# Six-layer causal linear-attention decoder with differential cross-attention and adaptive feed-forward mixing

A Trainium2 kernel in Tile, and a series of changes to it. Each change is traced through the code, then its result is given.

Each of eight batches passes through six decoder layers, split into the generator stages `stage_q`, `stage_s`, `stage_w` and `stage_f`, and then through `stage_p`, a differential cross-attention made of four units a batch (32 in all) and three `stage_ff` cycles. `run_tasks` advances these generators from a heap of task times, so the heap decides the order in which the instructions are written; `us(x)` is x / 25 of a task time. Activations stay in `xr[b]` up to the `stage_ff` cycles, the layer weights are split into high and low F32R parts, and most working tiles come from tagged slots in SBUF and the eight PSUM banks (four `q`, two `h`, one `o`, one `av`). Data and slot dependences are tracked per tile, and `follow` adds order-only edges among the TensorE instructions, the table activations and the DMAs issued through `send`.

## The kernel

This version passes the check below.

~~~python
import heapq
from contextlib import ExitStack
import concourse.bass as bass
import concourse.tile as tile
from concourse import mybir
from concourse.masks import make_identity
from concourse._compat import with_exitstack
F32 = mybir.dt.float32
F32R = mybir.dt.float32r
BF16 = mybir.dt.bfloat16
I32 = mybir.dt.int32
AF = mybir.ActivationFunctionType
ALU = mybir.AluOpType
AX = mybir.AxisListType
PSUM = bass.MemoryType.PSUM
DRAM = bass.MemoryType.DRAM
NB = 8
NLAY = 6
P = 128
TABLE = True
ORD = True
F_Q = 0.125
WB = 4
WR = 4
LAG = 1
HHB = 3
GROUPS = ((0, 1, 2, 3, 4, 5, 6, 7),)
G = 1 / 16
T_S = 11 * G
T_W = 24.5 * G
T_F = 34 * G
Q_T = (2 * G, 3 * G, 4 * G, 5 * G, 6 * G, 7 * G, 7.6 * G, 8.2 * G, 8.8 * G)
S_T = (0.0, 2 * G, 5.5 * G, 4 * G, 7.5 * G)
S_E = 0.9 * G
S_F = (10.5 * G, 11.1 * G, G)
U_O = (1.5, 2.0, 2.4)
U_B0 = 10.0
UH = 7.4
U_P2 = 30.0
U_SET = 49.0
U_DMA = (11.0, 14.0, 1.0)
U_XO = 6.0
U_FF = 9.5
U_SLOW = 4
SD = 8
U_DT = 0.5
P_L = 1.35
X_O = (8.0, 16.0, 18.5)
U_V = 26.0
FFP = 3.1
F_O = (1.45, 2.0, 2.85, 7.6, 11.4, 14.5)
W_T = (3 * G, 4.5 * G, 5.5 * G, 8 * G)
F_P = 0.16
W_P = 1
M_W = 1
M_F = 1
M_V = 0
M_L = 11
TAIL = True
W_A = (0.03, 0.06)
T_U = (0.8, 1.0)
T_FF = 1.0
NOW = [0.0]
T_UU = 49.0
T_END = 50.7
def run_tasks(tasks):
    heap = [(t0, n, t0, ln, mk, None) for n, (t0, ln, mk) in enumerate(tasks)]
    heapq.heapify(heap)
    while heap:
        t, n, t0, ln, mk, g = heapq.heappop(heap)
        NOW[0] = t
        if g is None:
            g = mk()
            if g is None:
                continue
        try:
            f = next(g)
        except StopIteration:
            continue
        heapq.heappush(heap, (t0 + ln * f, n, t0, ln, mk, g))
@with_exitstack
def decoder_kernel(ctx: ExitStack, tc: tile.TileContext, A, out, nlay=NLAY, groups=GROUPS):
    nc = tc.nc
    pe, act, dve, pool, sp = nc.tensor, nc.scalar, nc.vector, nc.gpsimd, nc.sync
    cpool = ctx.enter_context(tc.tile_pool(name="const", bufs=1))
    sbp = ctx.enter_context(tc.tile_pool(name="sb", bufs=1))
    psp = ctx.enter_context(tc.tile_pool(name="ps", bufs=1, space=PSUM))
    drp = ctx.enter_context(tc.tile_pool(name="dr", bufs=1, space=DRAM))
    def C(name, shape, dt=F32):
        return cpool.tile(list(shape), dt, name=name)
    def S(tag, shape, dt=F32, bufs=1):
        return sbp.tile(list(shape), dt, tag=tag, name=tag, bufs=bufs)
    def T2(tag, bufs, dt=F32):
        return S(tag, [P, 2, 256], dt, bufs)
    PSB = {"q": 4, "h": 2, "o": 1, "av": 1}
    def PS(tag="q"):
        return psp.tile([P, 2, 256], F32, tag=tag, name="p_" + tag, bufs=PSB[tag])
    def half(t):
        return slice(t * P, (t + 1) * P)
    last_op = {}
    def follow(key, ins):
        if key in last_op:
            tc.add_manual_dep(ins.ins, last_op[key].name,
                              mybir.DependencyInfo(mybir.DependencyClass.NoSync, mybir.DependencyReason.DATA), reason="order")
        last_op[key] = ins.ins
    def table_op(ins):
        if TABLE:
            follow("table", ins)
    def mm(o, **kw):
        ins = pe.matmul(o, **kw)
        if ORD:
            follow("pe", ins)
    def tp(*a):
        ins = pe.transpose(*a)
        if ORD:
            follow("pe", ins)
    def mm3(o, w, x, start=True, stop=True, late="x"):
        order = [[(wh, xh) for (wh, wl), (xh, xl) in zip(w, x)],
                 [(wl, xh) if late == "x" else (wh, xl) for (wh, wl), (xh, xl) in zip(w, x)],
                 [(wh, xl) if late == "x" else (wl, xh) for (wh, wl), (xh, xl) in zip(w, x)]]
        order = sum(order, [])
        for i, (l, r) in enumerate(order):
            mm(o, lhsT=l, rhs=r, start=start and i == 0, stop=stop and i == len(order) - 1)
    xr = [C(f"xr{b}", [P, 2, 256]) for b in range(NB)]
    x_in = A["x"].rearrange("b (t p) d -> b p t d", p=P)
    out_v = out.rearrange("b (t p) d -> b p t d", p=P)
    sp.dma_start(out=xr[groups[0][0]], in_=x_in[groups[0][0]])
    ident = C("ident", [P, P])
    make_identity(nc, ident)
    maskT = C("maskT", [P, P])
    pool.memset(maskT, 1.0)
    pool.affine_select(maskT, maskT, [[-1, P]], ALU.is_ge, 0.0, base=0, channel_multiplier=1)
    maskT4 = maskT.unsqueeze(1).to_broadcast([P, 4, P])
    eo = C("eo", [P, 2])
    dve.tensor_reduce(eo, ident.rearrange("p (g e d) -> p e g d", e=2, d=16), AX.XY, ALU.add)
    epc = C("epc", [P, 1])
    dve.tensor_reduce(epc, ident.rearrange("p (c r) -> p c r", r=32)[:, :, 16:17], AX.XY, ALU.add)
    dve.tensor_scalar(epc, epc, 1e-6, None, ALU.mult)
    npass = nlay * len(groups)
    W = {}
    raws = {}
    def wload(kind, w, j=0):
        if w >= npass:
            return
        l = w % nlay
        r = T2("wraw", WR)
        if kind in "qkvo":
            sp.dma_start(out=r, in_=A["L0_attn_W" + kind][l].rearrange("(k p) n -> p k n", p=P))
        elif kind == "1":
            sp.dma_start(out=r, in_=A["L0_attn_W1"][l].rearrange("(k p) (j n) -> j p k n", p=P, n=256)[j])
        else:
            sp.dma_start(out=r, in_=A["L0_attn_W2"][l].rearrange("(j k p) n -> j p k n", p=P, k=2)[j])
        raws[kind, w, j] = r
    seq = [("q", 0), ("k", 0), ("v", 0), ("o", 0), ("1", 0)]
    for j in range(1, 4):
        seq += [("1", j), ("2", j - 1)]
    seq += [("2", 3)]
    nload = [0]
    def wnext(n):
        for _ in range(n):
            if nload[0] < npass * len(seq):
                kind, j = seq[nload[0] % len(seq)]
                wload(kind, nload[0] // len(seq), j)
                nload[0] += 1
    def wprep(kind, w, j=0):
        if w >= npass:
            return
        i = w * len(seq) + seq.index((kind, j))
        if i > 0:
            wnext(i + WR - nload[0])
        r = raws.pop((kind, w, j))
        tag = {"1": "w1", "2": "w2"}.get(kind, "wa")
        h = T2(tag + "h", WB, F32R)
        lo = T2(tag + "l", WB, F32R)
        dve.tensor_copy(h, r)
        (dve if w else pool).tensor_tensor(lo, r, h, ALU.subtract)
        W[kind, w, j] = (h, lo)
    bqk1 = C("bqk1", [P, 2, NLAY, 2])
    one = C("one", [P, 1])
    dve.memset(one, 1.0)
    mhalf = C("mhalf", [P, 2])
    dve.memset(mhalf, -0.5)
    bcol = C("bcol", [P, 72])
    rowd = drp.tile([18, 256], F32, name="rowd")
    def prep_biases():
        qkraw = T2("hf", 3).rearrange("p a b -> p (a b)")[0:24, 0:P]
        sp.dma_start(out=qkraw[0:12], in_=A["L0_attn_bq"].rearrange("l (c p) -> (l c) p", p=P))
        sp.dma_start(out=qkraw[12:24], in_=A["L0_attn_bk"].rearrange("l (c p) -> (l c) p", p=P))
        pt = PS()
        tp(pt[:, 0, 0:24], qkraw, ident[0:24, 0:24])
        dve.tensor_scalar(bqk1.rearrange("p a l c -> p (a l c)"), pt[:, 0, 0:24], 1.0, None, ALU.add)
        craw = T2("hf", 3).rearrange("p a b -> p (a b)")[0:72, 0:P]
        sp.dma_start(out=craw[0:48], in_=A["L0_attn_b1"].rearrange("l (c p) -> (l c) p", p=P))
        sp.dma_start(out=craw[48:60], in_=A["L0_attn_b2"].rearrange("l (c p) -> (l c) p", p=P))
        sp.dma_start(out=craw[60:72], in_=A["L0_attn_bo"].rearrange("l (c p) -> (l c) p", p=P))
        pt = PS()
        tp(pt[:, 0, 0:72], craw, ident[0:72, 0:72])
        dve.tensor_copy(bcol[:, 0:48], pt[:, 0, 0:48])
        dve.tensor_scalar(bcol[:, 48:72], pt[:, 0, 48:72], -1.0, None, ALU.mult)
        ra = T2("hf", 3)[0:18, 0, :]
        rb = T2("hf", 3)[0:18, 0, :]
        pool.memset(rb, 0.0)
        sp.dma_start(out=ra[0:6], in_=A["L0_attn_bv"])
        sp.dma_start(out=ra[6:12], in_=A["L0_attn_bo"])
        sp.dma_start(out=ra[12:18], in_=A["L0_attn_b2"])
        sp.dma_start(out=rb[7:12], in_=A["L0_attn_be2"][0:5])
        sp.dma_start(out=rb[12:18], in_=A["L0_attn_be1"])
        dve.tensor_tensor(ra, ra, rb, ALU.add)
        sp.dma_start(out=rowd, in_=ra)
    gb = {}
    def rload(which, w):
        if w < npass:
            t = S("row" + which, [P, 256], bufs=1)
            sp.dma_start(out=t, in_=rowd[6 * "vof".index(which) + w % nlay].unsqueeze(0).to_broadcast([P, 256]))
            gb[which, w] = t.unsqueeze(1).to_broadcast([P, 2, 256])
    def gload(which, w):
        if w < npass:
            l = w % nlay
            t = S("gb" + which, [P, 256], bufs=1)
            sp.dma_start(out=t, in_=A["L0_attn_g" + which][l].unsqueeze(0).to_broadcast([P, 256]))
            gb[which, w] = t.unsqueeze(1).to_broadcast([P, 2, 256])
    def b1col(l, f):
        return bcol[:, l * 8 + f:l * 8 + f + 1]
    def b2col(l, c):
        return bcol[:, 48 + l * 2 + c:49 + l * 2 + c]
    def bocol(l, c):
        return bcol[:, 60 + l * 2 + c:61 + l * 2 + c]
    def rstd_of(var, n, eng=None):
        e = eng or dve
        v = S("nv", [P, 32], bufs=2)[:, 0:n]
        if n == 2:
            z = S("nz", [P, 32], bufs=3)[:, 0:n]
            pool.tensor_scalar(v, var, 1e-5, 1.0, ALU.add, ALU.mult)
            pool.tensor_tensor(z, v, mhalf, ALU.pow)
            return z
        t = S("nt", [P, 32], bufs=2)[:, 0:n]
        z = S("nz", [P, 32], bufs=3)[:, 0:n]
        dve.tensor_scalar(v, var, 1e-5, None, ALU.add)
        dve.tensor_scalar(t.bitcast(I32), v.bitcast(I32), 1, None, ALU.logical_shift_right)
        dve.tensor_scalar(z.bitcast(I32), t.bitcast(I32), -1, 0x5F3759DF, ALU.mult, ALU.add)
        for _ in range(3):
            e.tensor_tensor(t, z, z, ALU.mult)
            if e is dve:
                e.scalar_tensor_tensor(t, t, -0.5, v, ALU.mult, ALU.mult)
                e.scalar_tensor_tensor(z, t, 1.5, z, ALU.add, ALU.mult)
            else:
                e.tensor_tensor(t, t, v, ALU.mult)
                e.tensor_scalar(t, t, -0.5, 1.5, ALU.mult, ALU.add)
                e.tensor_tensor(z, z, t, ALU.mult)
        return z
    def moments(y):
        st = S("bst", [P, 2, 6], bufs=2)
        mv = S("bmv", [P, 2, 2], bufs=2)
        for t in range(2):
            dve.bn_stats(st[:, t, :], y[:, t, :])
        for t in range(2):
            dve.bn_aggr(mv[:, t, :], st[:, t, :])
        return mv
    def normalize(y):
        mv = moments(y)
        z = rstd_of(mv[:, :, 1], 2)
        for t in range(2):
            dve.tensor_scalar(y[:, t, :], y[:, t, :], mv[:, t, 0:1], z[:, t:t + 1], ALU.subtract, ALU.mult)
    def normalize2(y, t0, step, eng=pool):
        mv = moments(y)
        z = rstd_of(mv[:, :, 1], 2, eng)
        nb = S("nb", [P, 2], bufs=2)
        eng.tensor_scalar(nb, mv[:, :, 0], -1.0, None, ALU.mult)
        eng.tensor_tensor(nb, nb, z, ALU.mult)
        yield t0 + step
        for t in range(2):
            act.activation(y[:, t, :], y[:, t, :], AF.Identity, scale=z[:, t:t + 1], bias=nb[:, t:t + 1])
    def affine(y, g, r, mode, t0):
        if mode == 1:
            mv = moments(y)
            for t in range(2):
                dve.scalar_tensor_tensor(y[:, t, :], y[:, t, :], mv[:, t, 0:1], g[:, t, :], ALU.subtract, ALU.mult)
            z = rstd_of(mv[:, :, 1], 2)
            for t in range(2):
                if r is None:
                    dve.tensor_scalar(y[:, t, :], y[:, t, :], z[:, t:t + 1], None, ALU.mult)
                else:
                    dve.scalar_tensor_tensor(y[:, t, :], y[:, t, :], z[:, t:t + 1], r[:, t, :], ALU.mult, ALU.add)
            yield t0
            return
        if mode == 2:
            mv = moments(y)
            z = rstd_of(mv[:, :, 1], 2)
            nb = S("nb", [P, 2], bufs=2)
            dve.scalar_tensor_tensor(nb, mv[:, :, 0], -1.0, z, ALU.mult, ALU.mult)
            yield t0
            for t in range(2):
                act.activation(y[:, t, :], y[:, t, :], AF.Identity, scale=z[:, t:t + 1], bias=nb[:, t:t + 1])
        else:
            normalize(y)
            yield t0
        pool.tensor_tensor(y, y, g, ALU.mult)
        if r is not None:
            pool.tensor_tensor(y, y, r, ALU.add)
    def transposed(y, tag="q"):
        pt = PS(tag)
        for t in range(2):
            for c in range(2):
                tp(pt[:, c, half(t)], y[:, t, half(c)], ident)
        return pt
    def to_T(y, bias, tag="q"):
        pt = transposed(y, tag)
        h = T2("xTh", 2, F32R)
        lo = T2("xTl", 2, F32R)
        yield 0.02
        for c in range(2):
            act.activation(h[:, c, :], pt[:, c, :], AF.Identity, bias=bias(c))
        yield 0.05
        for c in range(2):
            dve.scalar_tensor_tensor(lo[:, c, :], pt[:, c, :], bias(c), h[:, c, :], ALU.add, ALU.subtract)
        return h, lo
    st = {}
    stq, stk = [], []
    vaug = [C(f"vaug{i}", [P, 2, 16, 17]) for i in range(3)]
    for v in vaug:
        pool.memset(v[:, :, :, 16:17], 1.0)
    av_bank = PS("av")
    dve.memset(av_bank, 0.0)
    def split3(o, x, r, eng):
        (act.copy if eng == "act" else dve.tensor_copy)(o[:, 0, :], x)
        pool.tensor_tensor(r, x, o[:, 0, :], ALU.subtract)
        dve.tensor_copy(o[:, 1, :], r)
        pool.tensor_tensor(o[:, 2, :], r, o[:, 1, :], ALU.subtract)
    def flat(t):
        return t.rearrange("p a n -> p (a n)")
    def xload(b):
        if b != groups[0][0]:
            sp.dma_start(out=xr[b], in_=x_in[b])
        pool.tensor_tensor(xr[b], xr[b], gb["o", 0], ALU.add)
    def stage_q(w, b, k, last):
        l = w % nlay
        xh, xl = yield from to_T(xr[b], lambda c: bocol(l, c))
        yield Q_T[0]
        xs = [(xh[:, c, :], xl[:, c, :]) for c in range(2)]
        q2 = S("stq", [P, 2, 2, 256], F32, 4)
        kf = T2("kf", 5)
        us_, es = (q2[:, 0], kf), []
        for a, kind in enumerate("qk"):
            wh, wl = W[kind, w, 0]
            ps = PS()
            for m in range(2):
                mm3(ps[:, m, :], [(wh[:, c, half(m)], wl[:, c, half(m)]) for c in range(2)], xs)
                act.activation(us_[a][:, m, :], ps[:, m, :], AF.Identity, bias=bqk1[:, a, l, m:m + 1])
                yield Q_T[1 + 2 * a + m]
            if last:
                wprep(kind, w + 1)
            e = T2("qe", 2)
            act.activation(e, us_[a], AF.Relu, scale=-1.0, bias=one)
            es.append(e)
        wh, wl = W["v", w, 0]
        ps = PS()
        va = vaug[k % 3]
        for t in range(2):
            mm3(ps[:, t, :], [(xh[:, c, half(t)], xl[:, c, half(t)]) for c in range(2)],
                [(wh[:, c, :], wl[:, c, :]) for c in range(2)], late="w")
            yield Q_T[5 + t]
        for a in range(2):
            table_op(act.activation(es[a], es[a], AF.Exp, scale=-1.0))
        vr = gb["v", w].rearrange("p t (h m) -> p t h m", m=16)
        dve.tensor_tensor(va[:, :, :, 0:16], ps.rearrange("p t (h m) -> p t h m", m=16), vr, ALU.add)
        if last:
            wprep("v", w + 1)
            rload("v", w + 1)
        yield Q_T[7]
        dve.tensor_tensor(es[0], es[0], us_[0], ALU.max)
        for e in range(2):
            pool.tensor_scalar(q2[:, e], es[0], eo[:, e:e + 1], 1.0, ALU.mult, ALU.mult)
        yield Q_T[8]
        dve.tensor_tensor(kf, kf, es[1], ALU.max)
        st[b] = dict(v=va, q=q2, k=kf)
    def send(o, i):
        follow("sp", sp.dma_start(out=o, in_=i))
    def fill(tq, tk, dq, dk, h):
        for j, n in ((0, 3), (1, 2), (2, 1)):
            o = slice((0, 48, 80)[j], (48, 80, 96)[j])
            send(tq[o], dq[j].rearrange("(d h) n -> d (h n)", h=h).unsqueeze(0).to_broadcast([n, 16, 2048]))
            send(tk[o], dk[0:n].rearrange("j (d h) n -> j d (h n)", h=h))
    def stage_s(w, b, k):
        d = st[b]
        va, q2, kf = d["v"], d["q"], d["k"]
        avs = S("avs", [P, 4, 256])
        o = av_bank
        def scores(o4, m, jt):
            n = 256 if jt else P
            for g in range(4):
                r = slice(32 * g, 32 * g + 32)
                mm(o4[g].rearrange("p (e n) -> p e n", e=2), lhsT=kf[r, m, half(jt)], rhs=q2[r, :, m, 0:n], start=True, stop=True)
        def av(m, a1, a0):
            for s in range(2):
                for jt in (1, 0):
                    for c in range(4):
                        g, e, n = 2 * s + c // 2, c % 2, 256 if jt else P
                        r = a1[g // 2][:, g % 2, e, :] if jt else a0[g][:, m, half(e)]
                        mm(o[32 * c:32 * c + 17, s, 0:n], lhsT=va[:, jt, 8 * m + 4 * s + c, :], rhs=r,
                           start=jt == 1, stop=jt == 0, tile_position=(0, 32 * c))
        yield S_T[0]
        ps = [PS("q") for g in range(4)]
        for m in range(2):
            scores([ps[g][:, m, :] for g in range(4)], m, 0)
        yield S_T[0] + S_E
        a0 = [T2("a1", 4) for g in range(4)]
        for g in range(4):
            dve.tensor_tensor(a0[g].rearrange("p m (e n) -> p (m e) n", e=2), ps[g].rearrange("p m (e n) -> p (m e) n", e=2), maskT4, ALU.mult)
        a1s = []
        def second(m):
            yield S_T[2 + 2 * m]
            av(m, a1s[m], a0)
            yield S_T[2 + 2 * m] + S_E
            act.activation(avs[:, 2 * m:2 * m + 2, :], o, AF.Identity, bias=epc)
        for m in range(2):
            yield S_T[1 + 2 * m]
            ps = [PS("q") for g in range(4)]
            scores([flat(p) for p in ps], m, 1)
            yield S_T[1 + 2 * m] + S_E
            a1 = [S("stk", [P, 2, 2, 256], F32, 4) for i in range(2)]
            for g in range(4):
                act.copy(a1[g // 2][:, g % 2], ps[g])
            for g in range(4):
                x = a1[g // 2][:, g % 2, :, P:256]
                pool.affine_select(x, x, [[0, 2], [-1, P]], ALU.is_ge, 0.0, base=0, channel_multiplier=1)
            a1s.append(a1)
        for m in range(2):
            yield from second(m)
        ot = T2("hf", 3)
        for t in range(2):
            yield S_F[0] + S_F[2] * t
            pt = PS("q")
            for hg in range(4):
                tp(flat(pt)[:, half(hg)], avs[:, hg, half(t)], ident)
            yield S_F[1] + S_F[2] * t
            p3 = flat(pt).rearrange("p (h n) -> p h n", n=32)
            rd = S("rd", [P, 16, 1], bufs=2)
            dve.reciprocal(rd, p3[:, :, 16:17])
            dve.tensor_tensor(ot[:, t, :].rearrange("p (h n) -> p h n", n=16), p3[:, :, 0:16], rd.to_broadcast([P, 16, 16]), ALU.mult)
        d["o"] = ot
    def stage_w(w, b, k, last):
        pt = transposed(st[b]["o"], "q")
        num = T2("num", 1, F32R)
        rb = T2("rb2", 1, F32R)
        yield W_A[0]
        act.copy(num, pt)
        yield W_A[1]
        dve.tensor_tensor(rb, pt, num, ALU.subtract)
        yield W_T[0]
        wh, wl = W["o", w, 0]
        ps = PS("h")
        for t in range(2):
            mm3(ps[:, t, :], [(num[:, c, half(t)], rb[:, c, half(t)]) for c in range(2)],
                [(wh[:, c, :], wl[:, c, :]) for c in range(2)], late="w")
            yield W_T[1 + t]
        y = xr[b]
        dve.tensor_tensor(y, ps, y, ALU.add)
        if last:
            wprep("o", w + 1)
        yield from affine(y, gb["1", w], gb["f", w], M_W, W_T[3])
        if last:
            gload("1", w + 1)
            rload("f", w + 1)
    def stage_f(w, b, k, last):
        l = w % nlay
        xh, xl = yield from to_T(xr[b], lambda c: b2col(l, c), "h")
        xs = [(xh[:, c, :], xl[:, c, :]) for c in range(2)]
        hs = {}
        order = [(1, 0), (1, 1), (1, 2), (2, 0), (1, 3), (2, 1), (2, 2), (2, 3)]
        acc = None
        for n, (kind, j) in enumerate(order):
            t0 = F_P + n * F_Q
            yield t0
            wh, wl = W[str(kind), w, j]
            if kind == 1:
                ps = PS("h")
                for m in range(2):
                    mm3(ps[:, m, :], [(wh[:, c, half(m)], wl[:, c, half(m)]) for c in range(2)], xs)
                    if m == 1 or NOW[0] < T_UU:
                        yield t0 + (0.5, 0.8)[m] * F_Q
                hf = T2("hf", 3)
                for m in range(2):
                    table_op(act.activation(hf[:, m, :], ps[:, m, :], AF.Gelu, bias=b1col(l, 2 * j + m)))
                hs[j] = hf
            else:
                if acc is None:
                    acc = PS("o")
                hh, hl = hs[j]
                for t in range(2):
                    mm3(acc[:, t, :], [(hh[:, c, half(t)], hl[:, c, half(t)]) for c in range(2)],
                        [(wh[:, c, :], wl[:, c, :]) for c in range(2)], start=j == 0 and t == 0, stop=j == 3 and t == 1, late="w")
                    yield t0 + (0.5, 0.8)[t] * F_Q
            if last:
                wprep(str(kind), w + 1, j)
            if kind == 1:
                yield t0 + 1.15 * F_Q
                hh = T2("hh", HHB, F32R)
                hl = T2("hl", HHB, F32R)
                dve.tensor_copy(hh, hf)
                (pool if M_L >> j & 1 else dve).tensor_tensor(hl, hf, hh, ALU.subtract)
                hs[j] = (hh, hl)
        yield F_P + 8 * F_Q + 0.03
        y = xr[b]
        dve.tensor_tensor(y, acc, y, ALU.add)
        yield from affine(y, gb["2", w], gb["o", w + 1] if w + 1 < npass else rowb["be2"], M_F, F_P + 8 * F_Q + 0.18)
        if last:
            gload("2", w + 1)
            rload("o", w + 2)
    XA = {}
    gain = C("gain", [P, 1])
    identb = C("identb", [P, P], BF16)
    def prep_xattn():
        sp.dma_start(out=gain, in_=A["L0_xattn_gain"].unsqueeze(0).to_broadcast([P, 1]))
        mats = ("wq1", "wk1", "wq2", "wk2", "wv")
        raw = S("xraw", [P, 2 * len(mats), 16])
        for i, mat in enumerate(mats):
            for c in range(2):
                sp.dma_start(out=raw[:, 2 * i + c, :], in_=A["L0_xattn_" + mat].rearrange("(c h) e d -> c (h e) d", c=2)[c])
        bdm = T2("px", 1).rearrange("p a b -> p (a b)")[:, 0:P]
        pool.memset(bdm, 1.0)
        bd3 = bdm.rearrange("p (h d) -> p h d", d=16)
        pool.affine_select(bd3, bd3, [[-16, 8], [0, 16]], ALU.is_ge, 0.0, base=0, channel_multiplier=1)
        pool.affine_select(bd3, bd3, [[16, 8], [0, 16]], ALU.is_ge, 0.0, base=15, channel_multiplier=-1)
        dve.tensor_copy(identb, ident)
        for v in vx:
            pool.memset(v, 0.0)
            pool.memset(v[:, :, :, 16:17], 1.0)
        yield 0.4
        mq = C("xm", [P, 2, 256])
        def block(o, i):
            dve.tensor_tensor(o.rearrange("p (h d) -> p h d", h=8), raw[:, i, :].unsqueeze(1).to_broadcast([P, 8, 16]), bd3, ALU.mult)
        for mp in range(2):
            bd = T2("fo", 2)
            for i in range(4):
                block(bd[:, i // 2, half(i % 2)], 4 * mp + i)
            yield 0.6 + 0.6 * mp
            pt = PS("q")
            for c in range(2):
                mm(pt[:, 0, half(c)], lhsT=bd[:, 0, half(c)], rhs=bd[:, 1, half(c)], start=True, stop=True)
            act.mul(mq[:, mp, :].rearrange("p (ch d h) -> p ch d h", ch=4, h=4),
                    pt[:, 0, :].rearrange("p (ch h d) -> p ch d h", ch=4, h=4), 0.25)
            yield 0.9 + 0.6 * mp
        wv = C("xwv", [P, 2, P])
        bd = T2("fo", 2)
        for c in range(2):
            block(bd[:, 0, half(c)], 8 + c)
            dve.tensor_copy(bd[:, 1, half(c)].rearrange("p (x d h) -> p x d h", x=2, h=4), bd[:, 0, half(c)].rearrange("p (x h d) -> p x d h", x=2, h=4))
        yield 1.8
        pt = PS("q")
        for c in range(2):
            tp(pt[:, 0, half(c)], bd[:, 1, half(c)], ident)
        w3 = wv.rearrange("p c (h e) -> p (c h) e", e=16)
        p3 = pt[:, 0, :].rearrange("p (h e) -> p h e", e=16)
        sm = S("osm", [P, 16], bufs=1)
        dve.tensor_reduce(sm, p3, AX.X, ALU.add)
        dve.tensor_scalar(sm, sm, 1.0 / 16, None, ALU.mult)
        dve.tensor_tensor(w3, p3, sm.unsqueeze(2).to_broadcast([P, 16, 16]), ALU.subtract)
        yield 2.0
        wo = drp.tile([P, 2, 256], F32, name="xwo")
        raw2 = T2("fo", 2)
        sp.dma_start(out=raw2, in_=A["L0_xattn_wo"].rearrange("(t p) f -> p t f", p=P))
        yield 2.3
        pt = transposed(raw2, "q")
        wt = T2("fo", 2)
        act.copy(wt, pt)
        sp.dma_start(out=wo, in_=wt)
        XA.update(m=mq, wv=wv, wo=wo)
    rowb = {}
    def prep_rows():
        for nm, src in (("be2", A["L0_attn_be2"][nlay - 1]), ("gf", A["L0_attn_gf"]), ("bf", A["L0_attn_bf"])):
            t = C("row_" + nm, [P, 256])
            sp.dma_start(out=t, in_=src.unsqueeze(0).to_broadcast([P, 256]))
            rowb[nm] = t.unsqueeze(1).to_broadcast([P, 2, 256])
    def stage_p(b):
        y = xr[b]
        x0 = T2("px", 1)
        send(x0, x_in[b])
        yield from normalize2(y, 0.0, 0.14)
        pool.tensor_tensor(x0, x0, rowb["bf"], ALU.add)
        yield 0.27
        pool.tensor_tensor(y, y, rowb["gf"], ALU.mult)
        pool.tensor_tensor(y, y, x0, ALU.add)
        yield 0.40
        yield from normalize2(y, 0.40, 0.14)
    xst = {}
    vx = [C(f"vx{i}", [P, 2, 8, 32]) for i in range(3)]
    cnt = {}
    def turn(key, n):
        cnt[key] = cnt.get(key, -1) + 1
        return cnt[key] % n
    def PU(kind):
        if kind == "v":
            return PS("av")
        if NOW[0] < T_END:
            return PS("q")
        if kind == "1":
            return PS("qqo"[turn("1", 3)])
        return PS("q" if kind == "2" else "h")
    def ET():
        return T2(*(("wraw", WR), ("a1", 4))[turn("e", 2)])
    def us(x):
        return x / 25.0
    def setup_u(b, c):
        cx = S("cx", [P, 2, P], bufs=2)
        send(cx, A["ctx_1024"].rearrange("b (t p) d -> b p t d", p=P)[b, :, :, half(c)])
        yield us(3)
        cq = S("cq", [P, 2, P], bufs=1)
        pool.tensor_copy(cq.rearrange("p t (x d h) -> p (t x) d h", x=2, h=4), cx.rearrange("p t (x h d) -> p (t x) d h", x=2, h=4))
        yield us(4.6)
        pt = PU("x")
        for t in range(2):
            tp(pt[:, 0, half(t)], xr[b][:, t, half(c)], ident)
            tp(pt[:, 1, half(t)], cq[:, t, :], ident)
        yield us(5.1)
        xc = T2("wah", WB, F32R).bitcast(F32)
        act.copy(xc, pt)
        yield us(5.9)
        kp = S("pc", [P, 3, 512], BF16, 2)[:, :, 0:256]
        dk = drp.tile([3, P, 256], BF16, tag="xk", name="xk", bufs=4)
        split3(kp, xc[:, 1, :], S("kr", [P, 256]), "act")
        ps = PU("x")
        for mp in range(2):
            mm(ps[:, mp, :], lhsT=XA["m"][:, mp, half(c)], rhs=xc[:, 0, :], start=True, stop=True)
        yield us(7.1)
        qf = T2("wal", WB, F32R).bitcast(F32)
        act.copy(qf, ps)
        yield us(7.8)
        qp = S("pc", [P, 3, 512], BF16, 2)
        dq = drp.tile([3, P, 512], BF16, tag="xq", name="xq", bufs=4)
        split3(qp, flat(qf), flat(qf), "act")
        if c == 0:
            xst[b] = {}
        va = vx[turn("vx", 3)]
        xst[b].update({c: (dk, dq, va)})
        yield us(U_DMA[0])
        send(dk.rearrange("j p n -> p j n"), kp)
        yield us(U_DMA[1])
        send(dq.rearrange("j p n -> p j n"), qp)
        yield us(U_V)
        pv = PU("x")
        for t in range(2):
            mm(pv[:, 0, half(t)], lhsT=xc[:, 1, half(t)], rhs=XA["wv"][:, c, :], start=True, stop=True)
        yield us(U_V + 0.6)
        act.copy(va[:, :, :, 0:16], pv[:, 0, :].rearrange("p (t h m) -> p t h m", t=2, m=16))
    def stage_u(b, c, hh, u):
        if u < SD:
            stq.append(S("stq" if u < 4 else "stk", [P, 8, 256], BF16, 4))
            stk.append(S("kf", [P, 4, 256], BF16, 5) if u < 5 else S("w1h", [P, 4, 256], BF16, WB))
            pool.memset(stk[u][96:98], 1.0)
        tq, tk = stq[u % SD], stk[u % SD]
        dk, dq, va = xst[b][c]
        rs = slice(64 * hh, 64 * hh + 64)
        fill(flat(tq), flat(tk), dq[:, rs], dk[:, rs], 4)
        nm = S("nm", [P, 2, 8], bufs=2)
        pend = []
        for i in range(8):
            h, s = i // 2, i % 2
            yield us(U_B0 + i * UH / 8)
            ps = PU("1")
            for mp in range(2):
                mm(ps[:, mp, :], lhsT=tq[0:96, 2 * h + mp, half(s)], rhs=tk[0:96, h, :], start=True, stop=True)
            yield us(U_B0 + i * UH / 8 + 0.45)
            dve.tensor_reduce(nm[:, s, 2 * h:2 * h + 2], ps, AX.X, ALU.max)
        t = U_B0 + UH * 7 / 8 + U_O[0]
        yield us(t)
        nx = S("nx", [P, 2, 2, 8], BF16, bufs=2)
        pool.tensor_scalar(nm, nm, -1.0, 1.0, ALU.mult, ALU.mult)
        pool.tensor_copy(nx[:, :, 0, :], nm)
        pool.tensor_tensor(nx[:, :, 1, :], nm, nx[:, :, 0, :], ALU.subtract)
        yield us(t + U_O[2])
        pt = PU("x")
        for s in range(2):
            mm(pt[0:16, 0, half(s)], lhsT=nx[:, s].rearrange("p j n -> p (j n)"), rhs=identb, start=True, stop=True)
        yield us(t + U_O[2] + 0.4)
        mx = S("mx", [16, 256], BF16, bufs=2)
        act.copy(mx, pt[0:16, 0, :])
        yield us(t + U_O[2] + 0.4 + U_DMA[2])
        send(tq[96:98], mx)
    def stage_u2(b, c, hh, u):
        tq, tk = stq[u % SD], stk[u % SD]
        if u % 4 == 0:
            xst[b]["oc"] = T2("fo", 2)
        oc = xst[b]["oc"]
        va = xst[b][c][2]
        po = PU("v")
        for mp in range(2):
            es = []
            for h in range(4):
                t = (4 * mp + h) * UH / 8
                yield us(t)
                ps = PU("2")
                for k in range(2):
                    mm(ps[:, k, :], lhsT=tk[0:98, h, half(k)], rhs=tq[0:98, 2 * h + mp, :], start=True, stop=True)
                yield us(t + 0.5)
                e = ET()
                table_op(act.activation(e, ps, AF.Exp))
                es.append(e)
            yield us(t + U_O[1])
            for k in range(2):
                for h in range(4):
                    mm(po[32 * h:32 * h + 32, mp, :], lhsT=va[:, k, 4 * hh + h, :], rhs=es[h][:, k, :],
                       start=k == 0, stop=k == 1, tile_position=(0, 32 * h))
        t += U_O[1]
        yield us(t + 1.4)
        ov = T2("qe", 2)
        act.copy(ov, po)
        yield us(t + 2.2)
        pt = PU("x")
        for mp in range(2):
            for s in range(2):
                tp(pt[:, mp, half(s)], ov[:, mp, half(s)], ident)
        yield us(t + 2.9)
        p5 = pt.rearrange("p m (s h n) -> p m s h n", s=2, h=4)
        rc = S("rc", [P, 2, 2, 4], bufs=2)
        dve.reciprocal(rc, p5[:, :, :, :, 16])
        pool.tensor_scalar(rc[:, 1], rc[:, 1], gain, 1.0, ALU.mult, ALU.mult)
        c0 = (8 * c + 4 * hh) * 16
        og = oc[:, :, c0:c0 + 64].rearrange("p s (h n) -> p s h n", h=4)
        o2 = S("o2", [P, 2, 2, 4, 16], bufs=2)
        dve.tensor_tensor(o2.rearrange("p m s h n -> p (m s) h n"), p5[:, :, :, :, 0:16].rearrange("p m s h n -> p (m s) h n"),
                          rc.rearrange("p m s h -> p (m s) h").unsqueeze(3).to_broadcast([P, 4, 4, 16]), ALU.mult)
        pool.tensor_tensor(og, o2[:, 0], o2[:, 1], ALU.subtract)
    def stage_xo(b):
        oc = xst[b]["oc"]
        vr = S("ovr", [P, 32], bufs=1)
        sq = T2("hh", HHB, F32R).bitcast(F32)
        wo = T2("hl", HHB, F32R).bitcast(F32)
        send(wo, XA["wo"])
        o3 = oc.rearrange("p t (h m) -> p (t h) m", m=16)
        act.activation(sq, oc, AF.Square)
        yield us(0.7)
        dve.tensor_reduce(vr, sq.rearrange("p t (h m) -> p (t h) m", m=16), AX.X, ALU.add)
        dve.tensor_scalar(vr, vr, 1.0 / 16, None, ALU.mult)
        z = rstd_of(vr, 32, pool)
        yield us(X_O[0])
        on = T2("hh", HHB, F32R).bitcast(F32)
        pool.tensor_tensor(on.rearrange("p t (h m) -> p (t h) m", m=16), o3, z.unsqueeze(2).to_broadcast([P, 32, 16]), ALU.mult)
        yield us(X_O[1])
        pt = PU("x")
        for t in range(2):
            for c in range(2):
                tp(pt[:, c, half(t)], on[:, t, half(c)], ident)
        oT = T2("hl", HHB, F32R).bitcast(F32)
        yield us(X_O[1] + 0.6)
        act.copy(oT, pt)
        yield us(X_O[2])
        y = xr[b]
        ps = PU("x")
        for t in range(2):
            for c in range(2):
                mm(ps[:, t, :], lhsT=oT[:, c, half(t)], rhs=wo[:, c, :], start=c == 0, stop=c == 1)
        yield us(X_O[2] + 2.0)
        dve.tensor_tensor(y, ps, y, ALU.add)
        yield from normalize2(y, us(X_O[2] + 2.0), us(3.0))
    FW = {}
    def prep_ffn():
        def keep(nm, shape, src, parts=P):
            t = C("f_" + nm, [P] + shape)
            sp.dma_start(out=t[0:parts], in_=src)
            FW[nm] = t[0:parts]
        def col(x):
            return x.unsqueeze(1)
        keep("w4", [1], A["L0_ffn_cn_w4"], 64)
        keep("g2", [64], A["L0_ffn_gc_w2"])
        keep("g3", [1], A["L0_ffn_gc_w3"], 64)
        keep("cb1", [2], A["L0_ffn_cn_b1"].rearrange("(c p) -> p c", p=P))
        keep("cb2", [1], col(A["L0_ffn_cn_b2"]))
        keep("cb3", [1], col(A["L0_ffn_cn_b3"]), 64)
        keep("gb1", [1], col(A["L0_ffn_gc_b1"]))
        keep("gb2", [1], col(A["L0_ffn_gc_b2"]), 64)
        for nm, src in (("cb4", "cn_b4"), ("gb3", "gc_b3"), ("ar", "adaptive_range")):
            keep(nm, [1], A["L0_ffn_" + src].unsqueeze(0).to_broadcast([P, 1]))
        for nm in ("cb4", "gb3"):
            dve.tensor_scalar(FW[nm], FW[nm], 0.5, None, ALU.mult)
        ars = C("f_ars", [P, 3])
        dve.tensor_scalar(ars[:, 0:1], FW["ar"], 0.3, None, ALU.mult)
        dve.tensor_scalar(ars[:, 1:2], FW["ar"], 0.7, None, ALU.mult)
        FW["ars"] = ars
    def prep_mix():
        raw = [T2("hf", 3), T2("num", 1, F32R).bitcast(F32)]
        sp.dma_start(out=raw[0], in_=A["L0_ffn_cn_w1"].rearrange("(k p) n -> p k n", p=P))
        r2 = raw[1][:, :, 0:P]
        r3 = raw[1][:, 0, P:P + 64]
        sp.dma_start(out=r2, in_=A["L0_ffn_cn_w2"].rearrange("(k p) n -> p k n", p=P))
        sp.dma_start(out=r3, in_=A["L0_ffn_cn_w3"])
        g1 = T2("px", 1)[:, :, 0:P]
        sp.dma_start(out=g1, in_=A["L0_ffn_gc_w1"].rearrange("(k p) n -> p k n", p=P))
        yield 0.3
        for t in (raw[0], g1):
            dve.tensor_scalar(t[64:P, 0, :], t[64:P, 0, :], -1.0, None, ALU.mult)
        hi, lo = T2("xTh", 2, F32R), T2("xTl", 2, F32R)
        h2, l2 = T2("xTh", 2, F32R), T2("xTl", 2, F32R)
        yield 0.4
        for h, x in ((hi, raw[0]), (h2[:, :, 0:P], r2), (h2[:, 0, P:P + 64], r3)):
            dve.tensor_copy(h, x)
        yield 0.5
        for l, h, x in ((lo, hi, raw[0]), (l2[:, :, 0:P], h2[:, :, 0:P], r2), (l2[:, 0, P:P + 64], h2[:, 0, P:P + 64], r3)):
            pool.tensor_tensor(l, x, h, ALU.subtract)
        FW.update(c1=(hi, lo), c2=(h2[:, :, 0:P], l2[:, :, 0:P]), c3=(h2[:, 0, P:P + 64], l2[:, 0, P:P + 64]), g1=g1, r2=r2, r3=r3)
    fst = {}
    def PF():
        return PS("qhqqhqo"[turn("f", 7)])
    def stage_ff(b, cyc):
        q1 = slice(64, 128)
        if cyc == 0:
            fst[b] = {"o": xr[b]}
            dve.tensor_scalar(xr[b][:, :, q1], xr[b][:, :, q1], -1.0, None, ALU.mult)
        d = fst[b]
        o = d["o"]
        yield us(1.0)
        pt = PF()
        for t in range(2):
            for c in range(2):
                tp(pt[:, c, half(t)], o[:, t, half(c)], ident)
        xh, xl = T2("wah", WB, F32R), T2("wal", WB, F32R)
        yield us(F_O[0])
        act.copy(xh, pt)
        if cyc == 2:
            pool.tensor_tensor(xr[b], xr[b], o, ALU.add)
            d["xo"] = xr[b]
        yield us(F_O[1])
        dve.tensor_tensor(xl, pt, xh, ALU.subtract)
        if cyc == 0:
            sm = S("gsum", [P, 2], bufs=2)
            dve.tensor_reduce(sm, pt, AX.X, ALU.add)
            dve.tensor_scalar(sm, sm, 1.0 / 256, None, ALU.mult)
        yield us(F_O[2])
        hf = T2("hf", 3)
        ch, cl = FW["c1"]
        ps = [PF(), PF()]
        for m in range(2):
            mm3(ps[m][:, 0, :], [(ch[:, c, half(m)], cl[:, c, half(m)]) for c in range(2)], [(xh[:, c, :], xl[:, c, :]) for c in range(2)])
            yield us(F_O[2] + 0.7 + 0.7 * m)
            table_op(act.activation(hf[:, m, :], ps[m][:, 0, :], AF.Gelu, bias=FW["cb1"][:, m:m + 1]))
        if cyc == 0:
            pg = PF()
            for c in range(2):
                mm(pg[:, 0, 0:1], lhsT=FW["g1"][:, c, :], rhs=sm[:, c:c + 1], start=c == 0, stop=c == 1)
            g1 = S("gg1", [P, 1], bufs=3)
            table_op(act.activation(g1, pg[:, 0, 0:1], AF.Gelu, bias=FW["gb1"]))
        yield us(F_O[2] + 1.9)
        if cyc < 2:
            hh, hl = T2("hh", HHB, F32R), T2("hl", HHB, F32R)
            dve.tensor_copy(hh, hf)
            pool.tensor_tensor(hl, hf, hh, ALU.subtract)
        yield us(F_O[3])
        ps = PF()
        if cyc < 2:
            ch, cl = FW["c2"]
            mm3(ps[:, 0, :], [(ch[:, c, :], cl[:, c, :]) for c in range(2)], [(hh[:, c, :], hl[:, c, :]) for c in range(2)])
        else:
            for c in range(2):
                mm(ps[:, 0, :], lhsT=FW["r2"][:, c, :], rhs=hf[:, c, :], start=c == 0, stop=c == 1)
        yield us(F_O[3] + 0.7)
        h23 = T2("a1", 4)
        h2 = h23[:, 0, :]
        table_op(act.activation(h2, ps[:, 0, :], AF.Gelu, bias=FW["cb2"]))
        if cyc == 0:
            pg = PF()
            mm(pg[0:64, 0, 0:1], lhsT=FW["g2"], rhs=g1, start=True, stop=True)
            g2 = S("gg2", [64, 1], bufs=3)
            table_op(act.activation(g2, pg[0:64, 0, 0:1], AF.Gelu, bias=FW["gb2"]))
        yield us(F_O[3] + 1.2)
        if cyc < 2:
            hs = T2("hh", HHB, F32R)
            dve.tensor_copy(hs[:, 0, :], h2)
            pool.tensor_tensor(hs[:, 1, :], h2, hs[:, 0, :], ALU.subtract)
        yield us(F_O[4])
        ps = PF()
        if cyc < 2:
            mm3(ps[0:64, 0, :], [FW["c3"]], [(hs[:, 0, :], hs[:, 1, :])])
        else:
            mm(ps[0:64, 0, :], lhsT=FW["r3"], rhs=h2, start=True, stop=True)
        yield us(F_O[4] + 0.4)
        h3 = h23[0:64, 1, :]
        table_op(act.activation(h3, ps[0:64, 0, :], AF.Gelu, bias=FW["cb3"]))
        if cyc == 0:
            pg = PF()
            mm(pg[:, 0, 0:1], lhsT=g2.to_broadcast([64, P]), rhs=FW["g3"], start=True, stop=True)
            gt = S("gt", [P, 1], bufs=2)
            table_op(act.activation(gt, pg[:, 0, 0:1], AF.Tanh, bias=FW["gb3"], scale=0.5))
            base = S("base", [P, 1], bufs=8)
            dve.scalar_tensor_tensor(base, gt, 1.0, FW["ars"][:, 1:2], ALU.add, ALU.mult)
            dve.tensor_tensor(base, base, FW["ar"], ALU.subtract)
            dve.tensor_scalar(base, base, 0.1, None, ALU.add)
            d["base"] = base
        yield us(F_O[5])
        pz = PF()
        for t in range(2):
            mm(pz[:, 0, t:t + 1], lhsT=h3[:, half(t)], rhs=FW["w4"], start=True, stop=True)
        yield us(F_O[5] + 0.2)
        cp = S("cp", [P, 4], bufs=3)
        table_op(act.activation(cp[:, 0:2], pz[:, 0, 0:2], AF.Tanh, bias=FW["cb4"], scale=0.5))
        yield us(F_O[5] + 0.5)
        dve.tensor_scalar(cp[:, 0:2], cp[:, 0:2], 1.0, FW["ars"][:, 0:1], ALU.add, ALU.mult)
        dve.tensor_scalar(cp[:, 0:2], cp[:, 0:2], d["base"], None, ALU.add)
        dve.tensor_scalar(cp[:, 2:4], cp[:, 0:2], -1.0, None, ALU.mult)
        yield us(F_O[5] + 1.0)
        base_o = o
        if cyc == 2:
            base_o = d["xo"]
        no = T2(("w1h", "w1l", "w2h", "w2l")[2 * (cyc % 2) + b // 4], WB, F32R).bitcast(F32)
        for t in range(2):
            for q in range(2):
                dve.scalar_tensor_tensor(no[:, t, half(q)], o[:, t, half(1 - q)], cp[:, 2 * q + t:2 * q + t + 1], base_o[:, t, half(q)], ALU.mult, ALU.add)
        d["o"] = no
        if cyc == 2:
            y = no
            yield us(F_O[5] + 2.2)
            dve.tensor_scalar(y[:, :, q1], y[:, :, q1], -1.0, None, ALU.mult)
            yield from normalize2(y, us(F_O[5] + 2.2), us(2.5), dve if b % 2 else pool)
            sp.dma_start(out=out_v[b], in_=y)
    tasks = []
    def hook(t, f):
        tasks.append((t, 0.0, f))
    base = 0.0
    k = 0
    ready = {}
    for gi, grp in enumerate(groups):
        n = len(grp)
        per = max(n, 4)
        for l in range(nlay):
            w = gi * nlay + l
            for i, b in enumerate(grp):
                s = base + i
                last = i == n - 1
                if l == 0 and i:
                    hook(0.4 * i, lambda b=b: xload(b))
                tasks.append((s, 1.0, lambda w=w, b=b, k=k, last=last: stage_q(w, b, k, last)))
                tasks.append((s + T_S, 1.0, lambda w=w, b=b, k=k: stage_s(w, b, k)))
                tasks.append((s + T_W, 1.0, lambda w=w, b=b, k=k, last=last: stage_w(w, b, k, last)))
                tasks.append((s + T_F, 1.0, lambda w=w, b=b, k=k, last=last: stage_f(w, b, k, last)))
                ready[b] = s + T_F + 1.6
                k += 1
            base += per
    ntask = len(tasks)
    end1 = base - per + n - 1 + T_F + 1.4
    nu = 0
    order = [b for grp in groups for b in grp]
    t_u = T_UU - 48 + 8 * nlay
    for i, b in enumerate(order):
        tasks.append((max(ready[b], t_u - us(U_SET) - P_L), 1.0, lambda b=b: stage_p(b)))
        for n in range(4):
            c, hh = n // 2, n % 2
            if hh == 0:
                tasks.append((t_u - us(U_SET), 1.0, lambda b=b, c=c: setup_u(b, c)))
            a = (b, c, hh, nu)
            tasks.append((t_u - us(U_P2), 1.0, lambda a=a: stage_u(*a)))
            tasks.append((t_u, 1.0, lambda a=a: stage_u2(*a)))
            nu += 1
            t_end = t_u
            t_u += U_DT if nu < U_SLOW else us(UH)
        tasks.append((t_end + us(UH + U_XO), 1.0, lambda b=b: stage_xo(b)))
    t_f = t_u + us(U_FF)
    tasks.append((t_f - 2.0, 1.0, prep_mix))
    for cyc in range(3):
        for i, b in enumerate(order):
            tasks.append((t_f + us(8 * cyc + i) * FFP, 1.0, lambda b=b, cyc=cyc: stage_ff(b, cyc)))
    if not TAIL:
        del tasks[ntask:]
    first_post = min(ready.values())
    hook(max(first_post - 6, 3), prep_rows)
    tasks.append((max(first_post - 6, 3), 1.0, prep_xattn))
    hook(max(first_post - 2, 5), prep_ffn)
    wnext(WR)
    wprep("q", 0)
    prep_biases()
    for kk in "kv":
        wprep(kk, 0)
    rload("o", 0)
    rload("v", 0)
    xload(groups[0][0])
    rload("f", 0)
    gload("1", 0)
    gload("2", 0)
    hook(2.9, lambda: rload("o", 1))
    def first(part):
        for kind, j in part:
            wprep(kind, 0, j)
    hook(0.7, lambda: first(seq[3:7]))
    hook(1.3, lambda: first(seq[7:]))
    run_tasks(tasks)
_INS = [
    "x", "ctx_1024",
    "L0_attn_Wq", "L0_attn_bq", "L0_attn_Wk", "L0_attn_bk", "L0_attn_Wv", "L0_attn_bv", "L0_attn_Wo", "L0_attn_bo",
    "L0_attn_g1", "L0_attn_be1", "L0_attn_W1", "L0_attn_b1", "L0_attn_W2", "L0_attn_b2", "L0_attn_g2", "L0_attn_be2",
    "L0_attn_gf", "L0_attn_bf",
    "L0_xattn_wq1", "L0_xattn_wk1", "L0_xattn_wq2", "L0_xattn_wk2", "L0_xattn_wv", "L0_xattn_wo", "L0_xattn_gain",
    "L0_ffn_cn_w1", "L0_ffn_cn_b1", "L0_ffn_cn_w2", "L0_ffn_cn_b2", "L0_ffn_cn_w3", "L0_ffn_cn_b3", "L0_ffn_cn_w4", "L0_ffn_cn_b4",
    "L0_ffn_gc_w1", "L0_ffn_gc_b1", "L0_ffn_gc_w2", "L0_ffn_gc_b2", "L0_ffn_gc_w3", "L0_ffn_gc_b3", "L0_ffn_adaptive_range",
]
def kernel(**inputs):
    import numpy as _np
    import concourse.bacc as _bacc
    from concourse.bass_utils import run_bass_kernel_spmd as _run
    nc = _bacc.Bacc("TRN2", target_bir_lowering=False, num_devices=1)
    arrays, args = {}, {}
    for name in _INS:
        a = _np.ascontiguousarray(inputs[name])
        if a.ndim == 0:
            a = a.reshape(1)
        arrays[f"in_{name}_dram"] = a
        args[name] = nc.dram_tensor(f"in_{name}_dram", a.shape, mybir.dt.from_np(a.dtype), kind="ExternalInput").ap()
    out = nc.dram_tensor("out_0_dram", (8, 256, 256), F32, kind="ExternalOutput").ap()
    with tile.TileContext(nc, schedule_with_timeline_sim=True) as tc:
        decoder_kernel(tc, args, out)
    r = _run(nc, [arrays], core_ids=[0])
    return r.results[0]["out_0_dram"]
~~~

## The check

Each version is built for the chip and then run in the instruction-level simulator with its race detector on. The run must end, and the outputs must be finite and agree with the reference within bounds. A version can fail by a data race (a PSUM bank conflict among them), a semaphore race, a deadlock, NaN or inf, wrong values, a read of memory that it has not written, or a refusal by the build. The simulator fills memory that was never written with NaN and refuses most reads of bytes that still belong to an earlier tile. Tile gives a tile its slot at its first write; tiles of one tag take their slots in the order in which the code first writes them, while other ready work may be reordered; a deadlock over slots is found when the kernel is built.

## Change 1, to the kernel above

~~~diff
--- before.py
+++ after.py
@@ -37,8 +37,9 @@
 U_B0 = 10.0
 UH = 7.4
 U_P2 = 30.0
-U_SET = 49.0
-U_DMA = (11.0, 14.0, 1.0)
+U_SET = 58.0
+U_CX = 14.0
+U_DMA = (20.0, 23.0, 1.0)
 U_XO = 6.0
 U_FF = 9.5
 U_SLOW = 4
@@ -46,7 +47,7 @@
 U_DT = 0.5
 P_L = 1.35
 X_O = (8.0, 16.0, 18.5)
-U_V = 26.0
+U_V = 35.0
 FFP = 3.1
 F_O = (1.45, 2.0, 2.85, 7.6, 11.4, 14.5)
 W_T = (3 * G, 4.5 * G, 5.5 * G, 8 * G)
@@ -603,28 +604,28 @@
     def setup_u(b, c):
         cx = S("cx", [P, 2, P], bufs=2)
         send(cx, A["ctx_1024"].rearrange("b (t p) d -> b p t d", p=P)[b, :, :, half(c)])
-        yield us(3)
+        yield us(U_CX - 4)
         cq = S("cq", [P, 2, P], bufs=1)
         pool.tensor_copy(cq.rearrange("p t (x d h) -> p (t x) d h", x=2, h=4), cx.rearrange("p t (x h d) -> p (t x) d h", x=2, h=4))
-        yield us(4.6)
+        yield us(U_CX)
         pt = PU("x")
         for t in range(2):
             tp(pt[:, 0, half(t)], xr[b][:, t, half(c)], ident)
             tp(pt[:, 1, half(t)], cq[:, t, :], ident)
-        yield us(5.1)
+        yield us(U_CX + 0.5)
         xc = T2("wah", WB, F32R).bitcast(F32)
         act.copy(xc, pt)
-        yield us(5.9)
+        yield us(U_CX + 1.3)
         kp = S("pc", [P, 3, 512], BF16, 2)[:, :, 0:256]
         dk = drp.tile([3, P, 256], BF16, tag="xk", name="xk", bufs=4)
         split3(kp, xc[:, 1, :], S("kr", [P, 256]), "act")
         ps = PU("x")
         for mp in range(2):
             mm(ps[:, mp, :], lhsT=XA["m"][:, mp, half(c)], rhs=xc[:, 0, :], start=True, stop=True)
-        yield us(7.1)
+        yield us(U_CX + 2.5)
         qf = T2("wal", WB, F32R).bitcast(F32)
         act.copy(qf, ps)
-        yield us(7.8)
+        yield us(U_CX + 3.2)
         qp = S("pc", [P, 3, 512], BF16, 2)
         dq = drp.tile([3, P, 512], BF16, tag="xq", name="xq", bufs=4)
         split3(qp, flat(qf), flat(qf), "act")
~~~

The change starts setup_u and stage_p earlier through U_SET, loads cx about nine units sooner, and moves the later setup steps by U_CX, U_DMA and U_V to keep nearly their old times. Two things are to be checked: whether each earlier cx load finds one of its two slots free at its place in the sp order, and whether stage_p has finished xr[b] before setup_u transposes it.

With `U_SET = 58.0`, setup_u starts at 46.68, 47.68, 48.476, 49.068 and then every 0.592. The cx load is written at the start, and its only reader, the `pool.tensor_copy` into cq, 0.4 later. Copy n is thus written before load n+1, and load n+2 takes a slot whose reader is already written. That copy needs the one cq slot, whose transposes come 0.56 after their start, ahead of the next copy at 0.992. The sp order follows the same writing order, so no load waits on anything placed behind it.

stage_p for the first batch starts at 49 - 2.32 - 1.35 = 45.33, and stage_f last touches that batch at 43.315; later batches leave a wider gap. The last write of xr[b], in the second `normalize2`, is written 0.54 after that start, the transposes 1.91 after it. The tracked dependence makes them wait for it.

The moved steps fit too: xc at 47.26 takes the wah slot of Wq, last read at 47.1875, and the stores at 20 and 23 precede the fill at 28.

Verdict: it passes the check.

Result: the version passed the check.

## Change 2, to the kernel above

~~~diff
--- before.py
+++ after.py
@@ -601,8 +601,8 @@
     def us(x):
         return x / 25.0
     def setup_u(b, c):
-        cx = S("cx", [P, 2, P], bufs=2)
-        send(cx, A["ctx_1024"].rearrange("b (t p) d -> b p t d", p=P)[b, :, :, half(c)])
+        cx = S("cx", [P, 2, P], bufs=1)
+        sp.dma_start(out=cx, in_=A["ctx_1024"].rearrange("b (t p) d -> b p t d", p=P)[b, :, :, half(c)])
         yield us(3)
         cq = S("cq", [P, 2, P], bufs=1)
         pool.tensor_copy(cq.rearrange("p t (x d h) -> p (t x) d h", x=2, h=4), cx.rearrange("p t (x h d) -> p (t x) d h", x=2, h=4))
@@ -616,13 +616,14 @@
         act.copy(xc, pt)
         yield us(5.9)
         kp = S("pc", [P, 3, 512], BF16, 2)[:, :, 0:256]
-        dk = drp.tile([3, P, 256], BF16, tag="xk", name="xk", bufs=4)
-        split3(kp, xc[:, 1, :], S("kr", [P, 256]), "act")
+        dk = drp.tile([3, P, 256], BF16, tag="xk", name="xk", bufs=2)
+        split3(kp, xc[:, 1, :], T2("wal", WB, F32R).bitcast(F32)[:, 0, :], "act")
+        sp.dma_start(out=dk.rearrange("j p n -> p j n"), in_=kp)
         ps = PU("x")
         for mp in range(2):
             mm(ps[:, mp, :], lhsT=XA["m"][:, mp, half(c)], rhs=xc[:, 0, :], start=True, stop=True)
         yield us(7.1)
-        qf = T2("wal", WB, F32R).bitcast(F32)
+        qf = T2("wah", WB, F32R).bitcast(F32)
         act.copy(qf, ps)
         yield us(7.8)
         qp = S("pc", [P, 3, 512], BF16, 2)
~~~

The change cuts cx to one buffer and dk to two, takes the cx load out of the sp order, adds an early store of kp, and moves the kr and qf scratch to wal and wah. Two things are to be checked: whether wah has a slot for each qf while xc and the last Wo are live, and whether both writes of dk precede every fill that reads it.

wah has four slots, held in the last layer by Wq, Wk, Wv and Wo. The last batch's stage_q reads Wq last at 47.1875 and Wk last at 47.3125. setup_u starts at 47.04, so xc is first written at 47.244 and qf at 47.324: xc takes Wq's slot and qf takes Wk's. qf is finished by `split3` at 47.352, xc by the pv matmuls at 48.08, Wo at 48.8125. Later setups start at 48.04, 48.836, 49.428 and then every 0.592, so two xc and one qf, or Wo with one of each, stay within four. The wal scratch at 47.276 finds the low part of Wq released.

dk is stored after `split3` has filled kp, and stored again with the same bytes at 11. The first fill is written at 49 - 30 = 19, so it depends on both stores. The third dk is first written at 49.072, after the first dk's last fill at 48.3; in the steady part a dk lives from 5.9 to 26.4, and the next but one begins at 35.5.

The single cx slot is read at 3, and the next load is at 14.8 or later.

Verdict: it passes the check.

Result: the version passed the check.

## Change 3, to the kernel above

~~~diff
--- before.py
+++ after.py
@@ -713,19 +713,19 @@
         p5 = pt.rearrange("p m (s h n) -> p m s h n", s=2, h=4)
         rc = S("rc", [P, 2, 2, 4], bufs=2)
         dve.reciprocal(rc, p5[:, :, :, :, 16])
-        pool.tensor_scalar(rc[:, 1], rc[:, 1], gain, 1.0, ALU.mult, ALU.mult)
+        dve.tensor_scalar(rc[:, 1], rc[:, 1], gain, None, ALU.mult)
         c0 = (8 * c + 4 * hh) * 16
         og = oc[:, :, c0:c0 + 64].rearrange("p s (h n) -> p s h n", h=4)
-        o2 = S("o2", [P, 2, 2, 4, 16], bufs=2)
-        dve.tensor_tensor(o2.rearrange("p m s h n -> p (m s) h n"), p5[:, :, :, :, 0:16].rearrange("p m s h n -> p (m s) h n"),
-                          rc.rearrange("p m s h -> p (m s) h").unsqueeze(3).to_broadcast([P, 4, 4, 16]), ALU.mult)
-        pool.tensor_tensor(og, o2[:, 0], o2[:, 1], ALU.subtract)
+        o2 = S("o2", [P, 2, 4, 16], bufs=2)
+        for mp, dst in ((0, og), (1, o2)):
+            dve.tensor_tensor(dst, p5[:, mp, :, :, 0:16], rc[:, mp].unsqueeze(3).to_broadcast([P, 2, 4, 16]), ALU.mult)
+        pool.tensor_tensor(og, og, o2, ALU.subtract)
     def stage_xo(b):
         oc = xst[b]["oc"]
         vr = S("ovr", [P, 32], bufs=1)
         sq = T2("hh", HHB, F32R).bitcast(F32)
         wo = T2("hl", HHB, F32R).bitcast(F32)
-        send(wo, XA["wo"])
+        sp.dma_start(out=wo, in_=XA["wo"])
         o3 = oc.rearrange("p t (h m) -> p (t h) m", m=16)
         act.activation(sq, oc, AF.Square)
         yield us(0.7)
@@ -949,7 +949,7 @@
             tasks.append((t_u, 1.0, lambda a=a: stage_u2(*a)))
             nu += 1
             t_end = t_u
-            t_u += U_DT if nu < U_SLOW else us(UH)
+            t_u += 1.0 if nu < U_SLOW else us(UH)
         tasks.append((t_end + us(UH + U_XO), 1.0, lambda b=b: stage_xo(b)))
     t_f = t_u + us(U_FF)
     tasks.append((t_f - 2.0, 1.0, prep_mix))
~~~

The change forms the head difference in og with two VectorE products and a smaller o2, issues the wo load outside the sp order, and spaces the first units by 1.0. Two things are to be checked: whether og holds the first product before the in-place subtraction, and whether the PSUM tags that PU picks around T_END can be granted in the pe order at the new spacing.

`for mp, dst in ((0, og), (1, o2)):` writes the first product straight into og and the second into o2, after rc[:, 1] has been scaled by gain. `pool.tensor_tensor(og, og, o2, ALU.subtract)` then reads both, and the tracked dependences hold it behind both VectorE writes. Its output and first input are the same elements, so each is read before it is replaced. Each product has one PSUM input and the subtraction has none, as the Trainium skill's PSUM page requires of VectorE and GpSimd.

The units now stand at 49, 50, 51, 52 and then every 0.296. Unit 2 writes its scores from 50.2 to 50.459, still under tag `q`. Unit 3 starts its scores at 51.2 and asks for `o` at 51.274, after stage_f's last add from acc at 50.315. The first `h` for setup_u is at 51.112, after stage_f's last `h` read at 49.885.

Every PU tile is drained by ScalarE or VectorE in its own task, into slots freed by instructions already written. No grant needs a matmul further along the pe order. The first wo load, at 52.536, follows stage_f's last `hl` read at 50.2225, and the wo matmuls depend on the load itself.

Verdict: it passes the check.

Result: the version passed the check.

## Change 4, on top of change 1

~~~diff
--- before.py
+++ after.py
@@ -714,19 +714,19 @@
         p5 = pt.rearrange("p m (s h n) -> p m s h n", s=2, h=4)
         rc = S("rc", [P, 2, 2, 4], bufs=2)
         dve.reciprocal(rc, p5[:, :, :, :, 16])
-        pool.tensor_scalar(rc[:, 1], rc[:, 1], gain, 1.0, ALU.mult, ALU.mult)
+        dve.tensor_scalar(rc[:, 1], rc[:, 1], gain, None, ALU.mult)
         c0 = (8 * c + 4 * hh) * 16
         og = oc[:, :, c0:c0 + 64].rearrange("p s (h n) -> p s h n", h=4)
-        o2 = S("o2", [P, 2, 2, 4, 16], bufs=2)
-        dve.tensor_tensor(o2.rearrange("p m s h n -> p (m s) h n"), p5[:, :, :, :, 0:16].rearrange("p m s h n -> p (m s) h n"),
-                          rc.rearrange("p m s h -> p (m s) h").unsqueeze(3).to_broadcast([P, 4, 4, 16]), ALU.mult)
-        pool.tensor_tensor(og, o2[:, 0], o2[:, 1], ALU.subtract)
+        o2 = S("o2", [P, 2, 4, 16], bufs=2)
+        for mp, dst in ((0, og), (1, o2)):
+            dve.tensor_tensor(dst, p5[:, mp, :, :, 0:16], rc[:, mp].unsqueeze(3).to_broadcast([P, 2, 4, 16]), ALU.mult)
+        pool.tensor_tensor(og, og, o2, ALU.subtract)
     def stage_xo(b):
         oc = xst[b]["oc"]
         vr = S("ovr", [P, 32], bufs=1)
         sq = T2("hh", HHB, F32R).bitcast(F32)
         wo = T2("hl", HHB, F32R).bitcast(F32)
-        send(wo, XA["wo"])
+        sp.dma_start(out=wo, in_=XA["wo"])
         o3 = oc.rearrange("p t (h m) -> p (t h) m", m=16)
         act.activation(sq, oc, AF.Square)
         yield us(0.7)
@@ -950,7 +950,7 @@
             tasks.append((t_u, 1.0, lambda a=a: stage_u2(*a)))
             nu += 1
             t_end = t_u
-            t_u += U_DT if nu < U_SLOW else us(UH)
+            t_u += 1.0 if nu < U_SLOW else us(UH)
         tasks.append((t_end + us(UH + U_XO), 1.0, lambda b=b: stage_xo(b)))
     t_f = t_u + us(U_FF)
     tasks.append((t_f - 2.0, 1.0, prep_mix))
~~~

The change builds og from two VectorE products with a smaller o2, takes the wo load out of the sp order, and widens the first unit spacing to 1.0 on the retimed setup_u. Two things are to be checked: whether setup_u, stage_u and stage_u2 still get their slots in an order the pe and sp chains allow, and whether the unchained wo load waits for its hl slot.

setup_u starts at 46.68, 48.68, 49.976 and then every 0.592; units stand at 49, 50, 51, 52 and then every 0.296, each stage_u 1.2 earlier. xc is first written at 47.26 and 49.26, after the last reads of Wq (47.1875) and Wo (48.8125). cx is copied 0.4 after its load. The two pc slots are stored by 0.92, and the next kp comes at 1.204. Unit 0's fill at 47.8 finds one q2 live among four stq slots; unit 5 takes w1h at 51.392, after the last W1 matmul at 49.785. Tag `o` is next asked for at 51.274, after acc is read at 50.315. Every release is written before the request, so the pe and sp chains, which follow the same order, close no circle.

Replacing `send` for wo drops only an order edge. The first load is written at 52.536; stage_f's last hl read is at 50.2225. wo and oT are both read at 18.5, and the next stage_xo comes 29.6 later, so stage_xo holds at most two of the three hl slots; the stage_ff tiles that overlap the last stage_xo take the third one at a time. The wo matmuls depend on the load itself.

og receives its first product on VectorE, and the tracked dependence holds the subtraction behind it.

Verdict: it passes the check.

Result: the version passed the check.

## Change 5, on top of change 1

~~~diff
--- before.py
+++ after.py
@@ -611,7 +611,7 @@
         pt = PU("x")
         for t in range(2):
             tp(pt[:, 0, half(t)], xr[b][:, t, half(c)], ident)
-            tp(pt[:, 1, half(t)], cq[:, t, :], ident)
+            tp(pt[:, 1, half(t)], cx[:, t, :].rearrange("p (x h d) -> p x d h", x=2, h=4), ident)
         yield us(U_CX + 0.5)
         xc = T2("wah", WB, F32R).bitcast(F32)
         act.copy(xc, pt)
~~~

The change feeds the second transpose in setup_u from a rearranged view of cx, while the copy into cq stays but is no longer read. Two things are to be checked: whether pe.transpose accepts the multi-dimensional view of cx and yields the column order that cq gave, and whether the slots of cx and the unread cq are released in time for the next setup_u.

In cq, column x·64 + d·4 + h receives cx column x·64 + h·16 + d. The view `cx[:, t, :].rearrange("p (x h d) -> p x d h", x=2, h=4)` walks the same elements in that order, so the column order agrees. Its free part, however, has three dims: x with step 64 and count 2, d with step 1 and count 16, h with step 16 and count 4. For d and h to merge, d would need step 16·4 = 64 and it has 1. For x and d to merge, x would need step 16 and it has 64.

`tp` hands this view to `pe.transpose`. The Trainium skill's TensorE page gives a transpose as `out = in.T @ identity`, and a matmul as `lhsT.T @ rhs`, so the data is the stationary operand. That operand must be partitions by one free dim; cq's dense 128 columns were that form, and this view is not.

The slots are no obstacle: cx would be read 0.56 after its load, and cq, with no reader, is free after its copy. The first setup_u to reach `yield us(U_CX)` nevertheless stops the build at the second `tp`.

Verdict: the build refuses it.

Result: the version was refused by the build.

~~~text
AssertionError: matmul: the stationary operand (lhsT) lowers to [[256, 128], [64, 2], [1, 16], [16, 4]], which must be a [K, M] pattern with exactly one free dimension (got 4 dims including the partition dim); slice or rearrange lhsT so its free dims merge (the compiler back end: "RHS AP can only have one free dimension")
  line 983, in decoder_kernel: run_tasks(tasks)
  line 78, in run_tasks: f = next(g)
  line 614, in setup_u: tp(pt[:, 1, half(t)], cx[:, t, :].rearrange("p (x h d) -> p x d h", x=2, h=4), ident)
  line 115, in tp: ins = pe.transpose(*a)
~~~

## Change 6, to the kernel above

~~~diff
--- before.py
+++ after.py
@@ -378,8 +378,8 @@
     def fill(tq, tk, dq, dk, h):
         for j, n in ((0, 3), (1, 2), (2, 1)):
             o = slice((0, 48, 80)[j], (48, 80, 96)[j])
-            send(tq[o], dq[j].rearrange("(d h) n -> d (h n)", h=h).unsqueeze(0).to_broadcast([n, 16, 2048]))
-            send(tk[o], dk[0:n].rearrange("j (d h) n -> j d (h n)", h=h))
+            sp.dma_start(out=tq[o], in_=dq[j].rearrange("(d h) n -> d (h n)", h=h).unsqueeze(0).to_broadcast([n, 16, 2048]))
+            sp.dma_start(out=tk[o], in_=dk[0:n].rearrange("j (d h) n -> j d (h n)", h=h))
     def stage_s(w, b, k):
         d = st[b]
         va, q2, kf = d["v"], d["q"], d["k"]
@@ -574,7 +574,7 @@
     def stage_p(b):
         y = xr[b]
         x0 = T2("px", 1)
-        send(x0, x_in[b])
+        sp.dma_start(out=x0, in_=x_in[b])
         yield from normalize2(y, 0.0, 0.14)
         pool.tensor_tensor(x0, x0, rowb["bf"], ALU.add)
         yield 0.27
~~~

The change issues the DMAs of fill and the x0 load of stage_p directly on SP, outside the order that send imposes. Two things are to be checked: whether each fill still follows the stores of dq and dk and the last reads of the stq and stk tiles it overwrites, and whether waits for slots such as px stay satisfiable beside the sends that remain chained.

`follow` adds a `NoSync` edge, which orders the issue of DMAs and never their completion. The Trainium skill's DMA page states that only the completion semaphore tells a later DMA that data has landed. dk and dq are tracked DRAM tiles; their stores are written at 11 and 14 after setup_u starts, the first fill at 19. Each fill therefore waits on those stores with or without the chain. For u below 8 the tiles are new, and the release of their slots holds the first write. For u of 8 and above it refills `stq[u % SD]` and `stk[u % SD]`. In the steady part stage_u2 of unit u - 8 writes its last reading matmul 52.7 before t_u, and the fill comes 30 before, so the tracked write-after-read holds it. Rows 0 to 95 are filled; rows 96 and 97 belong to the memset and mx.

px has one slot. stage_p starts at 45.69, 47.486, 48.67 and then every 1.184, and x0 is last read 0.27 after its start. The earlier px tile, bdm, is finished near 39.2, and prep_mix asks at 57.464.

The sends left in the chain keep their writing order. mx needs fills, fills need the stores of dk and dq, and those stand earlier in the chain. No wait points forward.

Verdict: it passes the check.

Result: the version passed the check.
